# A change to a kernel

A Trainium2 kernel in Tile for eight cores. Each change is traced through the code before it is run; then its result is given, and at the end why.

## The inputs

From the reference program:

~~~python
kernel_name = 'mk_conv_preact_d1_conv_nchw128_cfd58e'
_drawn_inputs = setup_float32
def setup_float32(seed: int = 0):
    np.random.seed(seed)
    _w = jnp.asarray
    def _rec_inputs():
        import jax
        import jax.numpy as jnp
        _gk = jax.random.key(0)
        x = -0.0003929 + 0.9999 * jax.random.normal(jax.random.fold_in(_gk, 1), (2, 128, 256, 256), jnp.float32)
        return x
    x = _rec_inputs()
    def _L0_conv_setup():
        import jax, jax.numpy as jnp
        import numpy as np
        BS = 4
        NH = 8
        DH = 32
        DIN = 128
        DOUT = 128
        H = 256
        W = 256
        B = 2
        key = jax.random.key(0)
        k1, k2, k3 = jax.random.split(key, 3)
        x = jax.random.normal(k1, (B, DIN, H, W), jnp.float32)
        w_in = jax.random.normal(k2, (3 * NH * DH, DIN), jnp.float32) * 0.05
        b_in = jnp.full((3 * NH * DH,), 0.01, jnp.float32)
        w_out = jax.random.normal(k3, (DOUT, NH * DH), jnp.float32) * 0.05
        b_out = jnp.full((DOUT,), 0.01, jnp.float32)
        d = jnp.abs(jnp.arange(4 * BS, dtype=jnp.float32) - 2 * BS) ** 2.0
        vals = 1.0 / 16.0 * (d[:, None] + d[None, :]).reshape(-1)
        pce = jnp.tile(vals[None, :], (NH, 1)).astype(jnp.float32)
        return {'x': x, 'w_in': w_in, 'b_in': b_in, 'w_out': w_out, 'b_out': b_out, 'pce': pce}
    _L0_conv_all = _L0_conv_setup()
    _L0_conv_in = {k: v for k, v in _L0_conv_all.items() if k in ('w_in', 'b_in', 'w_out', 'b_out', 'pce', )}
    del _L0_conv_all
    return {
        "x": x,
        "L0_conv_w_in": _L0_conv_in["w_in"],
        "L0_conv_b_in": _L0_conv_in["b_in"],
        "L0_conv_w_out": _L0_conv_in["w_out"],
        "L0_conv_b_out": _L0_conv_in["b_out"],
        "L0_conv_pce": _L0_conv_in["pce"],
    }
def setup_float32(seed=0):
    import zlib
    import numpy as np
    out = dict(_drawn_inputs(seed))
    spreads = {'L0_conv_b_in': (0.009999999776482582, 0.2), 'L0_conv_b_out': (0.009999999776482582, 0.2)}
    factors = {}
    for name, (base, spread) in spreads.items():
        noise = np.random.default_rng([zlib.crc32(name.encode()), seed]).standard_normal(out[name].shape)
        drawn = base * np.exp(spread * noise) if base else spread * noise
        out[name] = jnp.asarray(drawn.astype(out[name].dtype))
    for name, factor in factors.items():
        out[name] = (out[name] * factor).astype(out[name].dtype)
    return out
def setup_inputs():
    return {k: jnp.asarray(v).astype(jnp.bfloat16) for k, v in setup_float32(0).items()}
~~~

## The kernel

This version passes the check below. Parts that the changes do not touch are left out, as marked.

~~~python
import numpy as np
import ml_dtypes
import concourse.bass as bass
from concourse import mybir
from concourse.replica_groups import get_cc_xor_peer_info
BF = mybir.dt.bfloat16
F32 = mybir.dt.float32
ACT = mybir.ActivationFunctionType
ALU = mybir.AluOpType
AX = mybir.AxisListType
NBF = ml_dtypes.bfloat16
POOL = mybir.EngineType.Pool
def input_shard_spec():
    return {}
def tables():
    ident = np.eye(128, dtype=np.float32)
    ones = np.zeros((128, 32), np.float32)
    for p in range(128):
        ones[p, p // 16] = 1.0
    sel = np.zeros((128, 2, 128), np.float32)
    for s in range(4):
        for a in range(8):
# ... lines 23 to 33 left out
def slow_path(tc, ins, out, xpad, vmap, cbf, grp_d):
# ... lines 35 to 37 left out
    QS = 1.0 / float(np.sqrt(32.0))
# ... lines 39 to 41 left out
    ):
        wraw = cp.tile([128, 6, 128], BF, name="s_wraw")
        nc.sync.dma_start(out=wraw[:], in_=w_in[:, :].rearrange("(n p) c -> p n c", p=128))
        woraw = cp.tile([128, 256], BF, name="s_woraw")
        nc.sync.dma_start(out=woraw[:], in_=w_out[:, :])
        cb = cp.tile([128, 416], BF, name="s_cb")
        nc.sync.dma_start(out=cb[:], in_=cbf[:, :])
        ident = cb[:, 0:128]
        grp = cp.tile([128, 128], F32, name="s_grp")
        nc.sync.dma_start(out=grp[:], in_=grp_d[0, :, 16:144])
        bb = cp.tile([128, 8], BF, name="s_bb")
        nc.sync.dma_start(out=bb[:, 0:6].unsqueeze(2), in_=b_in[:].rearrange("(n p o) -> p n o", p=128, o=1))
        nc.sync.dma_start(out=bb[:, 6:7], in_=b_out[:].rearrange("(p o) -> p o", o=1))
        raw = cp.tile([128, 192], BF, name="s_raw")
# ... lines 56 to 61 left out
        nb = cp.tile([128, 12, 12], F32, name="s_nb")
# ... lines 63 to 65 left out
        zt = cp.tile([128, 1056], BF, name="s_zt")
        nc.vector.memset(zt[:], 0.0)
        onerow = cp.tile([128, 128], BF, name="s_one")
        nc.vector.memset(onerow[:], 1.0)
        qbd = cp.tile([128, 2, 128], BF, name="s_qbd")
        nc.vector.memset(qbd[:], 0.0)
        wT = cp.tile([128, 8, 128], BF, name="s_wT")
        for i in range(8):
            tp = pp.tile([128, 128], BF, tag="s_a", name=f"s_tp{i}")
            nc.tensor.transpose(tp[:], wraw[:, i, :] if i < 6 else woraw[:, 128 * (i - 6):128 * (i - 5)], ident)
            nc.vector.tensor_copy(wT[:, i, :], tp[:])
        for b in range(2):
# ... lines 78 to 82 left out
            bst = cp.tile([128, 128, 6], F32, tag="s_bst", name=f"s_bst{b}")
            for q in range(8):
                xc = cp.tile([128, 32, 256], BF, tag="s_xc", name=f"s_xc{b}_{q}")
# ... lines 86 to 88 left out
            mv = cp.tile([128, 2], F32, tag="s_mv", name=f"s_mv{b}")
            nc.vector.bn_aggr(mv[:], bst[:].rearrange("p a b -> p (a b)"))
            sq = cp.tile([128, 1], F32, tag="s_sq", name=f"s_sq{b}")
            nc.vector.tensor_tensor(sq[:], mv[:, 0:1], mv[:, 0:1], op=ALU.mult)
            nc.vector.tensor_tensor(mv[:, 1:2], mv[:, 1:2], sq[:], op=ALU.add)
            gp = pp.tile([128, 2], F32, tag="s_a", name=f"s_gp{b}")
            nc.tensor.matmul(gp[:], grp[:], mv[:], start=True, stop=True)
            gm = cp.tile([128, 2], F32, tag="s_gm", name=f"s_gm{b}")
# ... lines 97 to 100 left out
            rs = cp.tile([128, 1], F32, tag="s_rs", name=f"s_rs{b}")
            nc.scalar.activation(rs[:], gm[:, 1:2], ACT.Ln)
            nc.scalar.activation(rs[:], rs[:], ACT.Exp, scale=-0.5)
            mh = cp.tile([128, 2], BF, tag="s_mh", name=f"s_mh{b}")
            nc.vector.tensor_copy(mh[:, 0:1], gm[:, 0:1])
            nc.vector.tensor_tensor(mh[:, 1:2], gm[:, 0:1], mh[:, 0:1], op=ALU.subtract)
            wS = cp.tile([128, 6, 128], BF, tag="s_wS", name=f"s_wS{b}")
            nc.vector.tensor_scalar(wS[:, 0:2, :], wT[:, 0:2, :], rs[:], QS, op0=ALU.mult, op1=ALU.mult)
            nc.vector.tensor_scalar(wS[:, 2:6, :], wT[:, 2:6, :], rs[:], None, op0=ALU.mult)
            bqv = cp.tile([128, 4], F32, tag="s_bqv", name=f"s_bqv{b}")
            for i, (wi, sc) in enumerate([(0, QS), (1, QS), (4, 1.0), (5, 1.0)]):
                nc.vector.tensor_scalar(bqv[:, i:i + 1], bb[:, wi:wi + 1], sc, None, op0=ALU.mult)
                bp = pp.tile([128, 2], F32, tag="s_a", name=f"s_bp{b}{i}")
# ... lines 114 to 116 left out
            bvb = cp.tile([128, 2], BF, tag="s_bvb", name=f"s_bvb{b}")
            nc.vector.tensor_copy(bvb[:], bqv[:, 2:4])
            yb = pp.tile([128, 1], F32, tag="s_a", name=f"s_yb{b}")
            for hg in range(2):
                nc.tensor.matmul(yb[:], wT[:, 6 + hg, :], bvb[:, hg:hg + 1], start=hg == 0, stop=hg == 1)
            bo = cp.tile([128, 1], F32, tag="s_bo", name=f"s_bo{b}")
            nc.vector.tensor_tensor(bo[:], yb[:], bb[:, 6:7], op=ALU.add)
            with tc.For_i(0, 256, 4) as i:
                with tc.For_i(0, 256, 4) as j:
                    xw = cp.tile([128, 12, 12], BF, tag="s_xw", name=f"s_xw{b}")
                    nc.sync.dma_start(out=xw[:], in_=xp[:, bass.ds(i, 12), bass.ds(j, 12)])
                    vm = cp.tile([128, 12, 12], BF, tag="s_vm", name=f"s_vm{b}")
# ... lines 129 to 131 left out
                    kp = pp.tile([128, 2, 144], F32, tag="s_k", name=f"s_kp{b}")
                    qp = pp.tile([128, 2, 16], F32, tag="s_a", name=f"s_qp{b}")
# ... lines 134 to 136 left out
                    kw = cp.tile([128, 2, 144], BF, tag="s_kw", name=f"s_kw{b}")
# ... lines 138 to 144 left out
                    sc = pp.tile([128, 144], F32, tag="s_s", name=f"s_sc{b}")
# ... lines 146 to 150 left out
                    s = cp.tile([128, 144], F32, tag="s_sb", name=f"s_sb{b}")
                    nc.vector.tensor_tensor(s[:], sc[:], nb[:].rearrange("p a b -> p (a b)"), op=ALU.add)
                    mx = cp.tile([128, 2], F32, tag="s_mx", name=f"s_mx{b}")
                    nc.vector.tensor_reduce(mx[:, 0:1], s[:], axis=AX.X, op=ALU.max)
                    nc.vector.tensor_scalar(s[:], s[:], mx[:, 0:1], None, op0=ALU.subtract)
                    p_ = cp.tile([128, 144], F32, tag="s_p", name=f"s_p{b}")
                    nc.scalar.activation(p_[:], s[:], ACT.Exp, accum_out=mx[:, 1:2])
                    nc.vector.reciprocal(mx[:, 1:2], mx[:, 1:2])
                    pb = cp.tile([128, 144], BF, tag="s_pb", name=f"s_pb{b}")
                    nc.vector.tensor_scalar(pb[:], p_[:], mx[:, 1:2], None, op0=ALU.mult)
                    t1 = pp.tile([128, 2, 128], BF, tag="s_t", name=f"s_t{b}")
                    nc.tensor.transpose(t1[:, 0, :], pb[:, 0:128], ident)
                    nc.tensor.transpose(t1[0:16, 1, :], pb[:, 128:144], ident)
                    pT = cp.tile([128, 2, 128], BF, tag="s_pT", name=f"s_pT{b}")
                    nc.vector.tensor_copy(pT[:, 0, :], t1[:, 0, :])
                    nc.vector.tensor_copy(pT[0:16, 1, :], t1[0:16, 1, :])
                    vp = pp.tile([128, 2, 256], F32, tag="s_v", name=f"s_vp{b}")
# ... lines 168 to 170 left out
                    vw = cp.tile([128, 2, 256], BF, tag="s_vw", name=f"s_vw{b}")
                    nc.scalar.activation(vw[:, 0, :], vp[:, 0, :], ACT.Copy)
                    nc.scalar.activation(vw[0:16, 1, :], vp[0:16, 1, :], ACT.Copy)
                    op = pp.tile([128, 2, 64], F32, tag="s_o", name=f"s_o{b}")
                    for hg in range(2):
                        f = slice(128 * hg, 128 * hg + 128)
                        c = slice(64 * hg, 64 * hg + 64)
                        nc.tensor.matmul(op[:, hg], vw[:, 0, f], pT[:, 0, c], start=True, stop=False)
                        nc.tensor.matmul(op[:, hg], vw[0:16, 1, f], pT[0:16, 1, c], start=False, stop=True)
                    on = cp.tile([128, 2, 16], BF, tag="s_on", name=f"s_on{b}")
                    for a in range(4):
                        pr = slice(32 * a, 32 * a + 32)
                        nc.vector.tensor_copy(on[pr, :, :], op[pr, :, 16 * a:16 * a + 16])
                    y = pp.tile([128, 4, 4], F32, tag="s_y", name=f"s_y{b}")
# ... lines 185 to 188 left out
                    yo = cp.tile([128, 4, 4], BF, tag="s_yo", name=f"s_yo{b}")
                    nc.vector.scalar_tensor_tensor(yo[:], y[:], bo[:], xq, op0=ALU.add, op1=ALU.add)
                    nc.sync.dma_start(out=out[b, :, bass.ds(i, 4), bass.ds(j, 4)], in_=yo[:])
def kernel(tc, ins, outs):
    nc = tc.nc
# ... lines 194 to 200 left out
    xpad = [nc.dram_tensor(f"xpad{b}", [128, 264, 264], BF) for b in range(2)]
    land = [nc.dram_tensor(f"landing{i}", [128, 256, 256], BF) for i in range(2)]
    QS = 1.0 / float(np.sqrt(32.0))
    keep = tc.sbuf_pool(name="keep", bufs=1)
    verdict = keep.__enter__().tile([1, 1], mybir.dt.int32, name="verdict")
    with (
        tc.sbuf_pool(name="const", bufs=1) as cp,
        tc.sbuf_pool(name="work", bufs=2) as wp,
        tc.psum_pool(name="ps", bufs=1) as pp,
        tc.tile_pool(name="vd", bufs=3, space=bass.MemoryType.DRAM) as dp,
    ):
        nc.scalar.preload_act_table_set("natural_log_exp_and_others")
        SP, PE, AC, DV = (mybir.EngineType.SP, mybir.EngineType.PE, mybir.EngineType.Activation, mybir.EngineType.DVE)
        order = tc.manual_schedule(engines={PE, AC, DV, POOL, SP})
        order.__enter__()
        wraw = cp.tile([128, 6, 128], BF, name="wraw")
        nc.scalar.dma_start(out=wraw[:], in_=w_in[:, :].rearrange("(n p) c -> p n c", p=128))
        woraw = cp.tile([128, 256], BF, name="woraw")
        nc.scalar.dma_start(out=woraw[:], in_=w_out[:, :])
        cb = cp.tile([128, 416], BF, name="cb")
        nc.scalar.dma_start(out=cb[:], in_=cbf[:, :])
        ident, ones, sel = cb[:, 0:128], cb[:, 128:160], cb[:, 160:416].rearrange("p (g d) -> p g d", g=2)
        bb = cp.tile([128, 8], BF, name="bb")
        nc.gpsimd.dma_start(out=bb[:, 0:6].unsqueeze(2), in_=b_in[:].rearrange("(n p o) -> p n o", p=128, o=1))
        nc.gpsimd.dma_start(out=bb[:, 6:7], in_=b_out[:].rearrange("(p o) -> p o", o=1))
        pt = cp.tile([128, 205], BF, name="pt")
        for wa in range(4):
            src = bass.AP(pce.tensor if hasattr(pce, "tensor") else pce, 16 * wa, [[256, 8], [1, 4], [1, 205]])
            nc.gpsimd.dma_start(out=pt[wa:128:4, :], in_=src)
        pid = nc.sync.partition_id()
        xb = [cp.tile([128, 256, 40], BF, name=f"xb{b}") for b in range(2)]
        xv = [t[:, :, :] for t in xb]
        xrow = x.rearrange("b c h w -> b c (h w)")
        def xload(b, row, n):
            nc.sync.dma_start(
                out=xv[b][:, row:row + n, :],
                in_=xrow[b, :, bass.ds(32 * pid + (256 * row - 4), 256 * n)].rearrange("c (h w) -> c h w", w=256)[:, :, 0:40],
            )
        def xload_ends(b):
            for c, n, src in ((4, 32, 32 * pid), (0, 4, 4 * ((63 * pid) // 8)), (36, 4, 4 * (63 - (63 * (7 - pid)) // 8))):
                nc.sync.dma_start(out=xv[b][:, 0:256:255, c:c + n], in_=x[b, :, 0:256:255, bass.ds(src, n)])
        NKB, NVB = 3, 4
        kbd = [cp.tile([128, 2, 40, 4, 16], BF, name=f"kbd{i}") for i in range(NKB)]
        vbd = [cp.tile([128, 40, 128], BF, name=f"vbd{i}") for i in range(NVB)]
        SH = [(0, 2560), (2560, 2560), (5120, 2048), (7168, 1024)]
        spare = [kbd[2][:].rearrange("p g j h k -> p (g j h k)"), vbd[3][:].rearrange("p a b -> p (a b)")]
        share = [spare[q // 2][:, (SH[q][0] % 5120):(SH[q][0] % 5120) + SH[q][1]] for q in range(4)]
        for q in range(4):
            nc.sync.dma_start(out=share[q], in_=xrow[0, :, bass.ds(8192 * pid + SH[q][0], SH[q][1])])
        xload(0, 1, 31)
        xload(0, 32, 32)
        xload_ends(0)
        coret = cp.tile([128, 144], F32, name="coret")
        nc.sync.dma_start(out=coret[:].unsqueeze(1), in_=core_d[bass.ds(pid, 1), :, :].rearrange("a p f -> p a f"))
        corec, grp = coret[:, 0:16], coret[:, 16:144]
        nc.vector.memset(kbd[0][:], 0.0)
# ... lines 257 to 259 left out
        wT = cp.tile([128, 6, 128], BF, name="wT")
        woT = cp.tile([128, 2, 128], BF, name="woT")
        for i in range(8):
            tp = pp.tile([128, 128], BF, tag="m", bufs=3, name=f"tp{i}")
            src = wraw[:, i, :] if i < 6 else woraw[:, 128 * (i - 6):128 * (i - 5)]
            nc.tensor.transpose(tp[:], src, ident)
            nc.scalar.activation(wT[:, i, :] if i < 6 else woT[:, i - 6, :], tp[:], ACT.Copy)
        bst = cp.tile([128, 16, 6], F32, name="bst")
        def stat(b, k):
            nc.vector.bn_stats(bst[:, k, :], xv[b][:, 16 * k:16 * k + 16, 4:36])
        def moments(mine, n=16):
            nc.vector.bn_aggr(mine[:], bst[:, 0:n].rearrange("p a b -> p (a b)"))
            nc.vector.tensor_tensor(msq[:], mine[:, 0:1], mine[:, 0:1], op=ALU.mult)
            nc.vector.tensor_tensor(mine[:, 1:2], mine[:, 1:2], msq[:], op=ALU.add)
        asum = cp.tile([128, 2, 6], F32, name="asum")
        junk = wp.tile([128, 512], BF, tag="stg", name="junk")
# ... lines 276 to 286 left out
        ept = cp.tile([128, 205], BF, name="ept")
        nc.scalar.activation(ept[:], pt[:], ACT.Exp, scale=-1.0)
        def warm(k):
            wt = pp.tile([128, 2, 512], F32, tag="s", name="warm")
            for _ in range(k):
                nc.tensor.matmul(wt[:, 0, :], wT[:, 0, :], kbd[0][:].rearrange("p g j h k -> p (g j h k)")[:, 0:512], start=True, stop=True)
        warm(36)
        mine = [cp.tile([128, 2], F32, name=f"mine{b}") for b in range(2)]
        every = [cp.tile([128, 8, 2], F32, name=f"every{b}") for b in range(2)]
        msq = cp.tile([128, 1], F32, name="msq")
        moments(mine[0], 10)
        adev = cp.tile([128, 2], F32, name="adev")
        nc.vector.tensor_reduce(adev[:], asum[:], axis=AX.X, op=ALU.add)
        nc.vector.tensor_scalar(adev[:], adev[:], 1.0 / 8192.0, None, op0=ALU.mult)
        nc.vector.scalar_tensor_tensor(mine[0][:], mine[0][:], 5120.0 / 8192.0, adev[:], op0=ALU.mult, op1=ALU.add)
        with tc.collective(replica_groups=[list(range(8))], shared_outs=[every[0][:]], sems=1) as cc:
            cc.remote_dma_broadcast_einops(every[0][:], mine[0][:], remote_sem=cc.sems[0], repeat="R p f -> S p R f")
            nc.gpsimd.memset(xv[0][:, 64, 0:1], 0.0)
            cc.wait_inc(cc.sems[0], 16, acquire=[every[0][:]])
        for row, n in ((64, 32), (96, 32), (128, 64), (192, 63)):
            xload(0, row, n)
        t2 = cp.tile([128, 3, 3, 4, 4], BF, name="t2")
        ev = ept[:]
# ... lines 310 to 312 left out
        eb = cp.tile([128, 3, 3, 8, 16], BF, name="eb")
        CG = [1, 2, 0]
        for g in range(3):
            for dh in range(3):
                r0 = (CG[g] - dh) % 3
                n = len(range(r0, 8, 3))
                nc.gpsimd.tensor_copy(
                    eb[:, g, :, r0:8:3, :],
                    t2[:, :, dh].rearrange("p u a w -> p u (a w)").unsqueeze(2).to_broadcast([128, 3, n, 16]),
                )
        for k, row in enumerate((0, 7)):
            nc.gpsimd.tensor_scalar(eb[:, 2, :, row, :], eb[:, 2, :, row, :], corec[:, 8 + k:9 + k], None, op0=ALU.mult)
        nc.gpsimd.memset(kbd[2][:], 0.0)
        nc.gpsimd.memset(vbd[2][:], 0.0)
        wl = [(0, QS), (1, QS), (4, 1.0), (5, 1.0)]
        bqvs = [cp.tile([128, 4], F32, name=f"bqv{b}") for b in range(2)]
        wSs = [cp.tile([128, 6, 128], BF, name=f"wS{b}") for b in range(2)]
        mbs = [cp.tile([128, 2], BF, name=f"mb{b}") for b in range(2)]
        bos = [cp.tile([128, 1], F32, name=f"bo{b}") for b in range(2)]
        for b in range(2):
            for i, (wi, sc) in enumerate(wl):
                nc.vector.tensor_scalar(bqvs[b][:, i:i + 1], bb[:, wi:wi + 1], sc, None, op0=ALU.mult)
        st = cp.tile([128, 2], F32, name="st")
        mv = cp.tile([128, 2], F32, name="mv")
        var = cp.tile([128, 1], F32, name="var")
        sd = cp.tile([128, 1], F32, name="sd")
        rs = cp.tile([128, 1], F32, name="rs")
        bvb = cp.tile([128, 2], BF, name="bvb")
        gps = {}
        def scale_stats(b):
            nc.vector.tensor_reduce(st[:], every[b][:].rearrange("p r f -> p f r"), axis=AX.X, op=ALU.add)
            gp = pp.tile([128, 2], F32, tag="m", bufs=3, name=f"gp{b}")
            nc.tensor.matmul(gp[:], grp, st[:], start=True, stop=True)
            gps[b] = gp
            if b == 0:
                warm(8)
        def scale_weights(b):
            gp = gps[b]
            nc.vector.tensor_scalar(mv[:], gp[:], 1.0 / 32.0, None, op0=ALU.mult)
            nc.vector.tensor_tensor(var[:], mv[:, 0:1], mv[:, 0:1], op=ALU.mult)
            nc.vector.tensor_tensor(var[:], mv[:, 1:2], var[:], op=ALU.subtract)
            nc.vector.tensor_scalar(var[:], var[:], 0.0, 1e-5, op0=ALU.max, op1=ALU.add)
            nc.vector.tensor_copy(mbs[b][:, 0:1], mv[:, 0:1])
            nc.vector.tensor_tensor(mbs[b][:, 1:2], mv[:, 0:1], mbs[b][:, 0:1], op=ALU.subtract)
            nc.scalar.activation(sd[:], var[:], ACT.Ln)
            nc.scalar.activation(rs[:], sd[:], ACT.Exp, scale=-0.5)
            nc.vector.tensor_scalar(wSs[b][:, 4:6, :], wT[:, 4:6, :], rs[:], None, op0=ALU.mult)
            nc.vector.tensor_scalar(wSs[b][:, 0:2, :], wT[:, 0:2, :], rs[:], QS, op0=ALU.mult, op1=ALU.mult)
            nc.vector.tensor_scalar(wSs[b][:, 2:4, :], wT[:, 2:4, :], rs[:], None, op0=ALU.mult)
        pgood = cp.tile([128, 2], F32, name="pgood")
        psq = cp.tile([128, 205], F32, name="psq")
        nc.vector.tensor_tensor(psq[:], pt[:], pt[:], op=ALU.mult)
        nc.vector.tensor_reduce(pgood[:, 1:2], psq[:], axis=AX.X, op=ALU.max)
        nc.vector.tensor_scalar(pgood[:, 0:1], pgood[:, 1:2], 400.0, None, op0=ALU.is_le)
        def biases(b, part):
            bqv = bqvs[b]
            for i in part:
                bp = pp.tile([128, 2], F32, tag="m", bufs=3, name=f"bp{b}{i}")
                nc.tensor.matmul(bp[:], wSs[b][:, wl[i][0], :], mbs[b][:], start=True, stop=True)
                for k in range(2):
                    nc.vector.tensor_tensor(bqv[:, i:i + 1], bqv[:, i:i + 1], bp[:, k:k + 1], op=ALU.subtract)
        def out_bias(b):
            nc.vector.tensor_copy(bvb[:], bqvs[b][:, 2:4])
            yb = pp.tile([128, 1], F32, tag="m", bufs=3, name=f"yb{b}")
            for hg in range(2):
                nc.tensor.matmul(yb[:], woT[:, hg, :], bvb[:, hg:hg + 1], start=hg == 0, stop=hg == 1)
            nc.vector.tensor_tensor(bos[b][:], yb[:], bb[:, 6:7], op=ALU.add)
        scale_stats(0)
        scale_weights(0)
        qr = cp.tile([128, 2, 16, 128], BF, name="qr")
        vd = [nc.dram_tensor(f"vd{b}", [64, 10, 16, 256], BF) for b in range(2)]
        wvs = [w[:, 4:6, :].rearrange("p a b -> p (a b)") for w in wSs]
        def mt(name):
            return pp.tile([128, 512], F32, tag="m", bufs=3, name=name)
        kns = {}
        def kpart(n, hg, a, eng=None, ceng=None):
            b, t = divmod(n, 16)
            if n not in kns:
                kns[n] = wp.tile([128, 2, 4, 160], BF, tag="kn", name=f"kn{n}")
            kn = kns[n]
            ps = mt(f"kp{n}_{hg}{a}")
            for jj in range(2):
                c0 = 16 * t + 8 * a + 4 * jj
                nc.tensor.matmul(
                    ps[:, 160 * jj:160 * jj + 160].rearrange("p (i h w) -> p h i w", w=4, h=4),
                    wSs[b][:, 2 + hg, :],
                    xv[b][:, c0:c0 + 4, :].rearrange("p h (i w) -> p h i w", w=4),
                    start=True, stop=True,
                )
            dst = kn[:, hg, 2 * a:2 * a + 2].rearrange("p j k -> p (j k)")
            if eng == "act":
                nc.scalar.activation(dst, ps[:, 0:320], ACT.Copy)
            else:
                nc.vector.tensor_copy(dst, ps[:, 0:320])
            if a == 1:
                kb = kbd[n % NKB]
# ... lines 409 to 413 left out
        def qproj(n):
            b, t = divmod(n, 16)
            s0 = 4 * (n % 4)
            for hg in range(2):
                ps = mt(f"qp{n}_{hg}")
                nc.tensor.matmul(
                    ps[:].rearrange("p (j w h) -> p j w h", j=4, h=4), wSs[b][:, hg, :],
                    xv[b][:, 16 * t:16 * t + 16, 4:36].rearrange("p (j h) w -> p j w h", h=4),
                    start=True, stop=True,
                )
                nc.scalar.activation(qr[:, hg, s0:s0 + 4, :].rearrange("p j k -> p (j k)"), ps[:], ACT.Identity, bias=bqvs[b][:, hg:hg + 1])
        vns = {}
        def vpart(b, i, half, a, eng="dve"):
            if a == 0:
                vns[(b, i, half)] = wp.tile([128, 4, 256], BF, tag="vn", name=f"vn{b}_{i}_{half}")
            vn = vns[(b, i, half)]
            ps = mt(f"vp{b}_{i}_{half}{a}")
            for k in range(2):
                nc.tensor.matmul(
                    ps[:, 256 * k:256 * k + 256],
                    xv[b][:, 128 * half:128 * half + 128, 4 * i + 2 * a + k],
                    wvs[b], start=True, stop=True,
                )
            dst = vn[:, 2 * a:2 * a + 2].rearrange("p a b -> p (a b)")
            if eng == "act":
                nc.scalar.activation(dst, ps[:], ACT.Copy)
            else:
                nc.vector.tensor_copy(dst, ps[:])
            if a == 1:
                vwrite(b, i, half, vn[:])
        def vwrite(b, i, half, vn):
            nc.sync.dma_start(
                out=vd[b][32 * half:32 * half + 32, i, :, :].rearrange("j (h w) f -> j h (w f)", w=4),
                in_=vn.rearrange("p w f -> p (w f)"),
            )
        vst = {}
        def vramp(i):
            if i < 5:
                vn = wp.tile([128, 4, 256], BF, tag="p", bufs=10, name=f"vn{i}_r")[:]
            elif i < 9:
                if i % 2:
                    vst[i // 2] = wp.tile([128, 2, 4, 256], BF, tag="stg", name=f"vst{i}")
                vn = vst[(i - 1) // 2 if i % 2 == 0 else i // 2][:, (i - 1) % 2]
            else:
                vn = wp.tile([128, 4, 256], BF, tag="vn", name=f"vn{i}_r")[:]
            dst = vn.rearrange("p a b -> p (a b)")
            def mms(out, ks):
                for z, k in enumerate(ks):
                    nc.tensor.matmul(out[:, 256 * z:256 * z + 256], xv[0][:, 0:128, 4 * i + k], wvs[0], start=True, stop=True)
            for z in range(2):
                ps = mt(f"vr{i}_{z}")
                mms(ps, (2 * z, 2 * z + 1))
                if z:
                    nc.scalar.activation(dst[:, 512:1024], ps[:], ACT.Copy)
                else:
                    nc.vector.tensor_copy(dst[:, 512 * z:512 * z + 512], ps[:])
            vwrite(0, i, 0, vn)
        def vload(n, two=False):
            b, t = divmod(n, 16)
            vb = vbd[n % NVB]
            for a in range(8):
                (nc.scalar if two and a % 2 else nc.sync).dma_start(
                    out=vb[16 * a:16 * a + 16, :, 32 * (a % 4):32 * (a % 4) + 32],
                    in_=vd[b][4 * t:4 * t + 4, :, :, 32 * a:32 * a + 32].rearrange("j i k f -> k (j i) f"),
                )
        pu = {}
        pend = []
        def flush_mult():
            while pend:
                pend.pop(0)()
        def score_col(b, j):
            psa = pp.tile([128, 2, 512], F32, tag="s", name=f"sc{b}_{j}")
            psb = pp.tile([128, 512], F32, tag="sb", name=f"sd{b}_{j}")
            pt_ = wp.tile([128, 3, 3, 128], BF, tag="p", bufs=10, name=f"p{b}_{j}")
            n = 16 * b + j // 4
            u0, u1 = (1 if j == 0 else 0), (2 if j == 63 else 3)
            cols = []
            lo, hi = j - 1 + u0, j - 1 + u1
            while lo < hi:
                e = min(hi, (lo // 16 + 1) * 16)
                cols.append((lo, e))
                lo = e
            for g in range(3):
                for i in range(CG[g], 10, 3):
                    r0, r1 = max(0, i - 2), min(7, i) + 1
                    for lo, e in cols:
                        ua = lo - (j - 1)
                        for hg in range(2):
                            nc.tensor.matmul(
                                (psa[:, g] if g < 2 else psb[:])[64 * hg:64 * hg + 64, 0:384].rearrange("p (u k) -> p u k", u=3)[:, ua:ua + e - lo, 16 * r0:16 * r1],
                                kbd[n % NKB][:, hg, (j % 4) * 10 + i, :, :].rearrange("p h k -> p (h k)"),
                                qr[:, hg, lo % 16:lo % 16 + e - lo, 16 * r0:16 * r1],
                                start=True, stop=True,
                            )
            pv = pt_[:, :, u0:u1, :].rearrange("p s u k -> p s (u k)")
            ev_ = eb[:, :, u0:u1].rearrange("p s u r k -> p s (u r k)")
            nc.scalar.activation(pv[:, 0:2], psa[:, :, 128 * u0:128 * u1], ACT.Exp)
            nc.scalar.activation(pv[:, 2], psb[:, 128 * u0:128 * u1], ACT.Exp)
            flush_mult()
            pend.append(lambda: nc.vector.tensor_tensor(pv, pv, ev_, op=ALU.mult))
            pu[(b, j)] = pt_
        def pslot(b, j, g):
            return pu[(b, j)], g
        ssb = {}
        Rs = {}
        def sums(n):
            flush_mult()
            b, t = divmod(n, 16)
            ss = mt(f"ss{n}")
            A = [[(2, g), (5, g)] for g in range(3)]
            B = [[(3, g), (0, g)] for g in range(3)]
            C = [[(1, g), (4, g)] for g in range(3)]
# ... lines 526 to 528 left out
            for k, z in enumerate(rest):
                lists[k % 4] += z
            lists = [[(jj, g) for jj, g in z if 0 <= 4 * t - 1 + jj < 64] for z in lists]
            for k in range(max(map(len, lists))):
                for s in range(4):
                    if k >= len(lists[s]):
                        continue
                    jj, g = lists[s][k]
                    j = 4 * t - 1 + jj
                    c0, c1 = max(4 * t, j - 1), min(4 * t + 3, j + 1) + 1
                    p_, sl = pslot(b, j, g)
                    u0 = c0 - (j - 1)
                    nc.tensor.matmul(
                        ss[32 * s:32 * s + 32, 128 * (c0 - 4 * t):128 * (c1 - 4 * t)],
                        ones,
                        p_[:, sl, u0:u0 + c1 - c0, :].rearrange("p u k -> p (u k)"),
                        start=k == 0, stop=k == len(lists[s]) - 1, skip_group_check=True,
                    )
            ssb[n] = wp.tile([128, 512], BF, tag="ssb", name=f"ssb{n}")
            nc.scalar.activation(ssb[n][:], ss[:], ACT.Copy, accum_out=acc[:, 0, n:n + 1])
        Ls = {}
        def sumb(n):
            Ls[n] = wp.tile([128, 2, 512], F32, tag="L", bufs=1, name=f"L{n}")
            for hg in range(2):
                sp = mt(f"sp{n}_{hg}")
                nc.tensor.matmul(sp[:], sel[:, hg, :], ssb[n][:], start=True, stop=True)
                nc.scalar.activation(Ls[n][:, hg], sp[:], ACT.Ln)
        def recip(n):
            Rs[n] = wp.tile([128, 2, 512], BF, tag="R", bufs=2, name=f"R{n}")
            nc.scalar.activation(Rs[n][:], Ls[n][:], ACT.Exp, scale=-1.0, accum_out=acc[:, 1, n:n + 1])
        Os = {}
        Ons = {}
        def avpart(n, jj):
            b, t = divmod(n, 16)
            j = 4 * t - 1 + jj
            if not 0 <= j < 64:
                return
            first, last = (0 if t else 1), (5 if t < 15 else 4)
            if jj == first:
                Os[n] = pp.tile([128, 2, 512], F32, tag="O", bufs=1, name=f"O{n}")
            Ov = Os[n][:].rearrange("p g (j k) -> p g j k", j=4)
            for i in range(10):
                g = CG.index(i % 3)
                c0, c1 = max(4 * t, j - 1), min(4 * t + 3, j + 1) + 1
                r0, r1 = max(0, i - 2), min(7, i) + 1
                p_, sl = pslot(b, j, g)
                u0 = c0 - (j - 1)
                vb = vbd[(16 * b + j // 4) % NVB]
                for hg in range(2):
                    nc.tensor.matmul(
                        Ov[:, hg, c0 - 4 * t:c1 - 4 * t, 16 * r0:16 * r1],
                        vb[64 * hg:64 * hg + 64, (j % 4) * 10 + i, :],
                        p_[64 * hg:64 * hg + 64, sl, u0:u0 + c1 - c0, 16 * r0:16 * r1],
                        start=jj == first and i == 0, stop=jj == last and i == 9, skip_group_check=True,
                    )
            if jj == last:
                flush_mult()
                Ons[n] = wp.tile([128, 2, 512], BF, tag="On", name=f"On{n}")
                nc.vector.tensor_tensor(Ons[n][:], Os[n][:], Rs[n][:], op=ALU.mult)
        stg = {}
        sizes = [4, 4, 4, 2, 2, 2, 2, 2, 2, 2] + [1] * 6
        first_of = [sum(sizes[:k]) for k in range(len(sizes))]
        def piece(n):
            gi = max(k for k in range(len(sizes)) if first_of[k] <= n)
            return gi, n - first_of[gi], sizes[gi]
        def place(gi):
            t, w = first_of[gi], sizes[gi]
            return t // 16, 16 * (t % 16), 16 * w
        copied = [0]
        def ready(n):
            gi, _, w = piece(copied[0])
            return copied[0] < 32 and first_of[gi] + w <= n - 1
        def copy_next():
            gi, q, _ = piece(copied[0])
            copy(gi, q, q + 1)
            copied[0] += 1
        def yout(n):
            b, t = divmod(n, 16)
            y = mt(f"y{n}")
            for hg in range(2):
                nc.tensor.matmul(
                    y[:].rearrange("p (j h w) -> p j h w", j=4, h=4), woT[:, hg, :],
                    Ons[n][:, hg].rearrange("p (j w h) -> p j h w", j=4, h=4),
                    start=hg == 0, stop=hg == 1,
                )
            gi, q, w = piece(n)
            if q == 0:
                stg[gi] = wp.tile([128, 16 * w, 32], BF, tag="stg", name=f"stg{gi}")
            nc.vector.scalar_tensor_tensor(
                stg[gi][:, 16 * q:16 * q + 16, :], y[:].rearrange("p (h w) -> p h w", w=32), bos[b][:],
                xv[b][:, 16 * t:16 * t + 16, 4:36], op0=ALU.add, op1=ALU.add,
            )
        def peer(arm):
            return get_cc_xor_peer_info(arm.logical, arm.logical % 8, node_id_4=arm.node_id_4)
        acc = cp.tile([128, 2, 32], F32, name="acc")
        flags = cp.tile([128, 8], F32, name="flags")
        myflag = cp.tile([128, 1], F32, name="myflag")
        nc.gpsimd.memset(flags[:], 1.0)
        with tc.collective(
            replica_groups=[list(range(8))],
            shared_outs=[l[:, :, :] for l in land] + [every[1][:], flags[:]], sems=len(sizes) + 2,
        ) as cc:
            def fan_in(arm):
                return sum(
                    bin(get_cc_xor_peer_info(arm.logical + k, k, node_id_4=arm.node_id_4).peer_dma_mask).count("1")
                    for k in range(1, 8)
                )
            def send(gi):
                b, h, n = place(gi)
                for arm in tc.SwitchCoreId([POOL, SP], n=128):
                    r = arm.logical % 8
                    if r == 0:
                        nc.sync.dma_start(out=land[b][:, h:h + n, 0:32], in_=stg[gi][:])
                        cc.wait_inc(cc.sems[gi], fan_in(arm), acquire=[land[b][:, h:h + n, 32:256]])
                    else:
                        pi = peer(arm)
                        cc.remote_dma(
                            land[b][:, h:h + n, 32 * r:32 * r + 32], stg[gi][:], remote_sem=cc.sems[gi],
                            pid=pi.peer_pid, routing_id=pi.peer_routing_id, dma_engine_mask=pi.peer_dma_mask,
                        )
            def copy(gi, k0, k1):
                b, h, n = place(gi)
                for arm in tc.SwitchCoreId([SP], n=128):
                    if arm.logical % 8 == 0:
                        nc.sync.dma_start(
                            out=out[b, :, h + 16 * k0:h + 16 * k1, :], in_=land[b][:, h + 16 * k0:h + 16 * k1, :]
                        )
            def send_flag():
                good = cp.tile([128, 2, 32], F32, name="good")
                nc.vector.tensor_scalar(good[:], acc[:], 1e12, None, op0=ALU.is_lt)
                nc.vector.tensor_reduce(myflag[:], good[:].rearrange("p a b -> p (a b)"), axis=AX.X, op=ALU.min)
                for arm in tc.SwitchCoreId([POOL], n=128):
                    r = arm.logical % 8
                    if r == 0:
                        nc.gpsimd.tensor_copy(flags[:, 0:1], myflag[:])
                        cc.wait_inc(cc.sems[-1], fan_in(arm), acquire=[flags[:]])
                    else:
                        pi = peer(arm)
                        cc.remote_dma(
                            flags[:, r:r + 1], myflag[:], remote_sem=cc.sems[-1],
                            pid=pi.peer_pid, routing_id=pi.peer_routing_id, dma_engine_mask=pi.peer_dma_mask,
                        )
            def units(n):
                if n > 31:
                    return []
                b, t = divmod(n, 16)
                return [(b, j) for j in range(0 if t == 0 else 4 * t + 1, min(4 * t + 4, 63) + 1)]
            if True:
                todo = [(0, i, 1) for i in range(10)] + [(1, i, h) for h in range(2) for i in range(10)]
                def kq(n, ceng):
                    qproj(n)
                    for hg in range(2):
                        for a in range(2):
                            kpart(n, hg, a, "act" if a else "dve", ceng)
# ... lines 683 to 702 left out
                for n in range(32):
                    us = units(n + 1)
                    if n == 0:
                        for row, k in ((1, 63), (64, 64)):
                            xload(1, row, k)
                        xload_ends(1)
                    if n == 1:
                        for row, k in ((128, 64), (192, 63)):
                            xload(1, row, k)
                    c = {1: (0, 3), 2: (3, 6), 3: (6, 10), 4: (10, 13), 5: (13, 16)}.get(n)
                    bns = list(range(*c)) if c else []
                    if n == 6:
                        moments(mine[1])
                        cc.remote_dma_broadcast_einops(every[1][:], mine[1][:], remote_sem=cc.sems[-2], repeat="R p f -> S p R f")
                    if n == 7:
                        cc.wait_inc(cc.sems[-2], 16, acquire=[every[1][:]])
                    nv = (2, 2, 1, 1, 2, 2, 0, 0, 2, 2, 2, 2, 1, 1, 1, 1, 1, 1, 1, 1, 2, 2)[n] if n < 22 else 0
                    vs = [todo.pop(0) for _ in range(min(nv, len(todo)))]
                    pk = n + 3 < 32
                    K = [(lambda hg=hg, a=a: kpart(n + 3, hg, a)) if pk else None for hg in range(2) for a in range(2)]
                    V = [(lambda v=v, a=a: vpart(*v, a, "act" if a and n < 6 else "dve")) for v in vs for a in range(2)]
                    V += [None] * (4 - len(V))
                    A = [(lambda jj=jj: avpart(n, jj)) if n >= 0 else None for jj in range(6)]
                    on = n >= 0
                    extra = {}
                    if n == 0:
                        extra = {1: [lambda: biases(0, (2, 3))], 3: [lambda: out_bias(0)]}
                    if n == 7:
                        extra = {1: [lambda: scale_stats(1)], 2: [lambda: scale_weights(1)]}
                    if 8 <= n <= 11:
                        extra = {3: [lambda: biases(1, (n - 8,))]}
                    if n == 13:
                        extra = {2: [lambda: out_bias(1)]}
                    Q = [lambda: qproj(n + 3)] if pk else []
                    AV = [[a] if a else [] for a in A]
                    KP = [[k] if k else [] for k in K]
                    VP = [[v] if v else [] for v in V]
                    SM = [lambda: sums(n)]
                    SB = [lambda: sumb(n)]
                    YO = [lambda: yout(n - 1)] if n >= 1 else []
                    RC = [lambda: recip(n)]
                    periods = [
                        KP[0] + KP[1] + SM,
                        VP[2] + VP[3] + AV[0] + AV[1] + AV[2],
                        KP[2] + SB + YO + RC,
                        KP[3] + VP[0] + VP[1] + AV[3] + AV[4] + AV[5] + Q,
                    ]
                    if len(us) == 5:
                        score_col(*us.pop(0))
                    for k, fills in enumerate(periods):
                        if k < len(us):
                            score_col(*us[k])
                        for f in fills + extra.get(k, []):
                            f()
                        if bns:
                            stat(1, bns.pop(0))
                        if k == 2:
                            if n >= 1:
                                gi, q, w = piece(n - 1)
                                if q == w - 1:
                                    send(gi)
                            for _ in range(2 if n in (13, 20, 22, 28) else 1):
                                if ready(n):
                                    copy_next()
                    if n >= 0 and n + 3 < 32:
                        vload(n + 3)
                    if n == 31:
                        send_flag()
                flush_mult()
                yout(31)
                while copied[0] < 31:
                    copy_next()
                send(len(sizes) - 1)
                copy_next()
        mv4 = cp.tile([128, 4], F32, name="mv4")
        nc.vector.tensor_reduce(mv4[:, 0:1], flags[:], axis=AX.X, op=ALU.min)
        nc.vector.tensor_tensor(mv4[:, 0:1], mv4[:, 0:1], pgood[:, 0:1], op=ALU.min)
        nc.vector.memset(mv4[:, 1:2], 1.0)
        cnt = pp.tile([1, 1], F32, tag="m", bufs=3, name="cnt")
        nc.tensor.matmul(cnt[:], mv4[:, 0:1], mv4[:, 1:2], start=True, stop=True)
        nc.vector.tensor_copy(verdict[:], cnt[:])
        order.__exit__(None, None, None)
    ok = nc.values_load(verdict[0:1, 0:1], min_val=0, max_val=128)
    with tc.If(ok < 128):
        slow_path(tc, ins, out, xpad, vmap, cbf, core_d)
    keep.__exit__(None, None, None)
~~~

## The check

Each version is built for the chip and then run in the instruction-level simulator with its race detector on. The run must end, and the outputs must be finite and agree with the reference within bounds. A version can fail by a data race, a semaphore race, a deadlock, NaN or inf, wrong values, a read of memory that it has not written, or a refusal by the build. The simulator fills memory that was never written with NaN and refuses most reads of bytes that still belong to an earlier tile. Tile gives a tile its slot at its first write; tiles of one tag take their slots in the order in which the code first writes them, while other ready work may be reordered; a deadlock over slots is found when the kernel is built. The race detector takes semaphore waits and drains, with what follows from them, as order. Queue order serves between TensorE's matmuls and transposes, except in the row-tile case below; on another engine it does not order a compute instruction's write after an earlier compute instruction's read, whatever the distance. It also counts as data races, when nothing orders them, two engines on one PSUM bank and 32-partition quadrant, reads included; two matmuls from different row tiles of one tiling mode into one bank and quadrant; and two Pool instructions in which different Q7 cores both read or both write the same 16 partitions, the cores being counted from each operand's start partition. A wait on an engine's compute instruction covers its earlier compute instructions. Most reads of SBUF or PSUM bytes last written under another tensor's name are refused, padding included.

## Change 1, to the kernel above

~~~diff
--- before.py
+++ after.py
@@ -583,8 +583,12 @@
                     )
             if jj == last:
                 flush_mult()
-                Ons[n] = wp.tile([128, 2, 512], BF, tag="On", name=f"On{n}")
-                nc.vector.tensor_tensor(Ons[n][:], Os[n][:], Rs[n][:], op=ALU.mult)
+            halves = (2,) if n < 31 else {3: (0,), 4: (1,)}.get(jj, ())
+            for z in halves if n == 31 or jj == last else ():
+                f = slice(0, 512) if z == 2 else slice(256 * z, 256 * z + 256)
+                if z != 1:
+                    Ons[n] = wp.tile([128, 2, 512], BF, tag="On", name=f"On{n}")
+                nc.vector.tensor_tensor(Ons[n][:, :, f], Os[n][:, :, f], Rs[n][:, :, f], op=ALU.mult)
         stg = {}
         sizes = [4, 4, 4, 2, 2, 2, 2, 2, 2, 2] + [1] * 6
         first_of = [sum(sizes[:k]) for k in range(len(sizes))]
@@ -602,21 +606,27 @@
             gi, q, _ = piece(copied[0])
             copy(gi, q, q + 1)
             copied[0] += 1
-        def yout(n):
+        slot = cp.tile([128, 2, 16, 256], BF, name="slot")
+        def yout(n, z=None):
             b, t = divmod(n, 16)
-            y = mt(f"y{n}")
+            r0, rn = (0, 16) if z is None else (8 * z, 8)
+            y = mt(f"y{n}_{r0}")
             for hg in range(2):
                 nc.tensor.matmul(
-                    y[:].rearrange("p (j h w) -> p j h w", j=4, h=4), woT[:, hg, :],
-                    Ons[n][:, hg].rearrange("p (j w h) -> p j h w", j=4, h=4),
+                    y[:, 0:32 * rn].rearrange("p (j h w) -> p j h w", j=rn // 4, h=4), woT[:, hg, :],
+                    Ons[n][:, hg, 32 * r0:32 * (r0 + rn)].rearrange("p (j w h) -> p j h w", j=rn // 4, h=4),
                     start=hg == 0, stop=hg == 1,
                 )
             gi, q, w = piece(n)
-            if q == 0:
-                stg[gi] = wp.tile([128, 16 * w, 32], BF, tag="stg", name=f"stg{gi}")
+            if n >= 30:
+                dst = slot[:, n - 30, r0:r0 + rn, 0:32]
+            else:
+                if q == 0:
+                    stg[gi] = wp.tile([128, 16 * w, 32], BF, tag="stg", name=f"stg{gi}")
+                dst = stg[gi][:, 16 * q:16 * q + 16, :]
             nc.vector.scalar_tensor_tensor(
-                stg[gi][:, 16 * q:16 * q + 16, :], y[:].rearrange("p (h w) -> p h w", w=32), bos[b][:],
-                xv[b][:, 16 * t:16 * t + 16, 4:36], op0=ALU.add, op1=ALU.add,
+                dst, y[:, 0:32 * rn].rearrange("p (h w) -> p h w", w=32), bos[b][:],
+                xv[b][:, 16 * t + r0:16 * t + r0 + rn, 4:36], op0=ALU.add, op1=ALU.add,
             )
         def peer(arm):
             return get_cc_xor_peer_info(arm.logical, arm.logical % 8, node_id_4=arm.node_id_4)
@@ -626,7 +636,7 @@
         nc.gpsimd.memset(flags[:], 1.0)
         with tc.collective(
             replica_groups=[list(range(8))],
-            shared_outs=[l[:, :, :] for l in land] + [every[1][:], flags[:]], sems=len(sizes) + 2,
+            shared_outs=[l[:, :, :] for l in land] + [every[1][:], flags[:], slot[:, :, :, 32:256]], sems=len(sizes) + 3,
         ) as cc:
             def fan_in(arm):
                 return sum(
@@ -645,6 +655,20 @@
                         cc.remote_dma(
                             land[b][:, h:h + n, 32 * r:32 * r + 32], stg[gi][:], remote_sem=cc.sems[gi],
                             pid=pi.peer_pid, routing_id=pi.peer_routing_id, dma_engine_mask=pi.peer_dma_mask,
+                        )
+            def finish_rows(n, r0, rn, sem):
+                for arm in tc.SwitchCoreId([POOL, SP], n=128):
+                    r = arm.logical % 8
+                    if r == 0:
+                        cc.wait_inc(sem, fan_in(arm), acquire=[slot[:, n - 30, r0:r0 + rn, 32:256]])
+                        h = 16 * (n - 16) + r0
+                        nc.sync.dma_start(out=out[1, :, h:h + rn, :], in_=slot[:, n - 30, r0:r0 + rn, :])
+                    else:
+                        pi = peer(arm)
+                        cc.remote_dma(
+                            slot[:, n - 30, r0:r0 + rn, 32 * r:32 * r + 32], slot[:, n - 30, r0:r0 + rn, 0:32],
+                            remote_sem=sem, pid=pi.peer_pid, routing_id=pi.peer_routing_id,
+                            dma_engine_mask=pi.peer_dma_mask,
                         )
             def copy(gi, k0, k1):
                 b, h, n = place(gi)
@@ -741,11 +765,17 @@
                     SB = [lambda: sumb(n)]
                     YO = [lambda: yout(n - 1)] if n >= 1 else []
                     RC = [lambda: recip(n)]
+                    H0 = []
+                    if n == 31:
+                        def h0():
+                            yout(31, 0)
+                            finish_rows(31, 0, 8, cc.sems[len(sizes) - 1])
+                        H0 = [h0]
                     periods = [
                         KP[0] + KP[1] + SM,
                         VP[2] + VP[3] + AV[0] + AV[1] + AV[2],
                         KP[2] + SB + YO + RC,
-                        KP[3] + VP[0] + VP[1] + AV[3] + AV[4] + AV[5] + Q,
+                        KP[3] + VP[0] + VP[1] + AV[3] + H0 + AV[4] + AV[5] + Q,
                     ]
                     if len(us) == 5:
                         score_col(*us.pop(0))
@@ -759,21 +789,19 @@
                         if k == 2:
                             if n >= 1:
                                 gi, q, w = piece(n - 1)
-                                if q == w - 1:
+                                if n == 31:
+                                    finish_rows(30, 0, 16, cc.sems[gi])
+                                elif q == w - 1:
                                     send(gi)
+                        if k == 0:
                             for _ in range(2 if n in (13, 20, 22, 28) else 1):
                                 if ready(n):
                                     copy_next()
                     if n >= 0 and n + 3 < 32:
                         vload(n + 3)
-                    if n == 31:
-                        send_flag()
-                flush_mult()
-                yout(31)
-                while copied[0] < 31:
-                    copy_next()
-                send(len(sizes) - 1)
-                copy_next()
+                yout(31, 1)
+                finish_rows(31, 8, 8, cc.sems[len(sizes)])
+                send_flag()
         mv4 = cp.tile([128, 4], F32, name="mv4")
         nc.vector.tensor_reduce(mv4[:, 0:1], flags[:], axis=AX.X, op=ALU.min)
         nc.vector.tensor_tensor(mv4[:, 0:1], mv4[:, 0:1], pgood[:, 0:1], op=ALU.min)
~~~

### Trace

1. Hunks in order.
 - avpart: for n = 31 the O·R multiply is split into columns 0:256 (after jj = 3) and 256:512 (after jj = 4). It touches Os (two banks), Rs and Ons.
 - yout: gains z, and for n ≥ 30 writes new tile `slot` [128, 2, 16, 256] BF in cp instead of stg.
 - collective: `slot[:, :, :, 32:256]` joins shared_outs, and sems becomes len(sizes)+3.
 - new finish_rows: peers write core 0's SBUF slot, and core 0 waits and stores to out.
 - H0 goes between AV[3] and AV[4] at n = 31.
 - copy_next moves from k == 2 to k == 0. At n = 31 finish_rows(30) replaces send. The tail loop is removed and send_flag goes last.

2. Is half 0 of O complete after jj = 3? For n = 31, t = 15, first = 0, last = 4. jj = 0..4 give j = 59..63. Column ranges `max(4 * t, j - 1)` to `min(4 * t + 3, j + 1)` are 60; 60–61; 60–62; 61–63; 62–63. Columns 60 and 61, O columns 0:256, receive nothing from j = 63. Half 0 is final at jj = 3.

3. Is the mid-group read legal? `stop` comes only at jj = 4, i = 9. The PSUM page of the Trainium skill says that hardware allows a synchronised read of a partial sum inside a group. The next matmuls carry start=False, so no bits are cleared; they add or first-write in columns 256:512.

4. Can DVE read a bank of O while PE writes it for jj = 4? Both halves of O share the two banks. PE order at n = 31 is avpart(31,3), the y31_0 matmuls, avpart(31,4). The y31_0 matmuls read Ons[31] columns 0:256, which the DVE multiply writes, so PE waits for that multiply before them and hence before jj = 4. Same-bank tracking within a tensor gives that order as well. The second multiply needs the jj = 4 results. Closed by H0's position together with the Ons dependency.

5. Other n in avpart: n = 0 has last = 5, halves = (2,), f = 0:512, so the multiply is as before. n = 15 has last = 4, and jj = 5 returns since j = 64. n = 31 with jj = 0..2 gives `()`. Ons[31] is created only for z = 0. Rs[31] is written by recip in period 2, ahead of AV[3]. `units(32)` is empty and sums(31) calls flush_mult, so no pending multiply touches p; dropping the tail flush loses nothing.

6. yout shapes. z = 0: r0 = 0, rn = 8; Ons columns 0:256 as j = 2, h = 4 gives w = 32; y[:, 0:256] likewise. z = 1: Ons 256:512, xv rows 248:256, slot rows 8:16. n = 30: all 16 rows, y[:, 0:512]. Each destination is [128, rn, 32]. Reads of y stop at 32·rn, so no unwritten PSUM is read. The engine is DVE with one PSUM input, which is legal.

7. Semaphore indices. first_of gives 26..31 for gi 10..15. There are 19 sems: 0..13 for send, 14 for n = 30, 15 for the first half of 31, `cc.sems[len(sizes)]` = 16 for the second, 17 = [-2] for every[1], 18 = [-1] for flags. No semaphore serves two transfers. Each wait but the one for every[1] is fan_in(arm), the sum of the seven peers' mask bits; on those semaphores each peer does one remote_dma per semaphore with that mask. The counts agree.

8. Does every row get stored without the tail loop? Ready requires first_of + w ≤ n − 1.
 - Pieces 0–3 go at n = 5–8 and 4–7 at 9–12.
 - n = 13 takes 8 and 9, 14 takes 10, 15 takes 11, then 16–19 take 12–15.
 - n = 20 takes 16 and 17 (18 ≤ 19); 21 takes 18; 22 takes 19 and the second try fails (22 ≤ 21 is false).
 - 23 and 24 take 20 and 21; 25 and 26 take 22 and 23; 27 takes 24.
 - n = 28 takes 25 and 26 (27 ≤ 27); 29 takes 27; 30 takes 28; 31 takes 29 (30 ≤ 30).
 copied ends at 30 exactly. finish_rows stores n = 30 at rows 224:240, and n = 31 at 240:248 and 248:256 of batch 1. Everything is covered once.

9. Does a copy precede its send? send(gi) comes at n = first + w, k = 2; the earliest copy is at n = first + w + 1, k = 0. For piece 29, send at n = 30 and copy at n = 31. The acquire on land stands before the read.

10. finish_rows bytes. Core 0 writes slot[..., 0:32] by DVE in yout; peer r writes 32r:32r+32, r = 1..7, filling 32:256 under the name slot. `cc.wait_inc(..., acquire=[slot[..., 32:256]])` is traced before the sync DMA that reads all 256, so the DMA depends on the wait and on yout. Peers read their own 0:32, which yout wrote immediately before. Rows of the three calls are disjoint, and nothing rewrites slot. Can a peer write before core 0's slot is available? The region is in shared_outs and cp has bufs=1, with no other tile in those bytes. The DMA waiting on another engine inside a SwitchCoreId arm is new in form (the old send had only disjoint accesses); the handling rests on the builder's dependency tracking.

11. Deadlock between cores? Core 0 waits for peers in finish_rows(30), H0, (31, 8), then flags. Peers issue remote DMAs in the same sequence and wait for nothing that core 0 sends after the n = 6 broadcast. On core 0 the PE and DVE path to y31_8 does not depend on Pool's waits or on the stores. Moving copy to k == 0 makes SP wait earlier, but only on sends already issued. No cycle.

12. send_flag. acc columns are complete after sums(31) and recip(31); the acquire of flags still precedes the mv4 reduction. slow_path's conditional follows as before.

13. Space: slot adds 2·16·256·2 = 16384 bytes. The visible cp large parts are xb 40960, kbd 30720, vbd 40960, qr 8192, slot 16384, wSs 3072, eb 2304, wraw and wT 1536 each, the others about 5.6 KB: about 151300. wp: stg 8192, kn 5120, vn 4096, p 23040, ssb 2048, L 4096, R 4096, On 4096 = 54784. The sum is about 206100 of about 212992, with under 1 KB for padding. Some 6 KB remain. Lines 257–259, 276–286 and 683–702 are left out, so an unseen tile there is not counted; the printed tiles fit.

14. Forecast. No printed line yields a fault. The riskiest access is core 0's SP read of slot 32:256 after remote writes, closed by the `wait_inc` with its acquire and full fan_in; next is the half read of O, closed by the Ons dependency ahead of AV[4]. Residual doubt is the space margin and the cross-engine wait inside the arm. The version is expected to pass.

Verdict before the run: it passes the check (chance of passing: 77 in 100).

### Result

The version was refused by the build.

~~~text
AssertionError: expected contiguous dims after the partition dim: ap=[[8192, 128], [256, 16], [1, 32]]
~~~

## Trying a fix

The message refuses an access pattern with partition step 8192, then 16 rows 256 elements apart, each of 32 elements. In `slot`, [128, 2, 16, 256], 2·16·256 = 8192, so this is a 16-row slice 32 wide, as the first call, `finish_rows(30, 0, 16, ...)`, hands to `remote_dma`. After the partition the dims leave holes: 256 is not 32. Destination and source have this same shape, so the message does not tell which was meant. The old `send` had a packed `stg` source and a strided DRAM destination. The repair must pack both SBUF sides, because packing one may leave the other refused. Putting the rank ahead of the rows does that with the same bytes and cures the two 8-row calls too. Core 0 must then restore the row order while storing, and the shared region becomes ranks 1:8.

~~~diff
--- before.py
+++ after.py
@@ -607,5 +607,5 @@
             copy(gi, q, q + 1)
             copied[0] += 1
-        slot = cp.tile([128, 2, 16, 256], BF, name="slot")
+        slot = cp.tile([128, 8, 2, 512], BF, name="slot")
         def yout(n, z=None):
             b, t = divmod(n, 16)
@@ -620,5 +620,5 @@
             gi, q, w = piece(n)
             if n >= 30:
-                dst = slot[:, n - 30, r0:r0 + rn, 0:32]
+                dst = slot[:, 0, n - 30, 32 * r0:32 * (r0 + rn)].rearrange("p (h w) -> p h w", w=32)
             else:
                 if q == 0:
@@ -637,5 +637,5 @@
         with tc.collective(
             replica_groups=[list(range(8))],
-            shared_outs=[l[:, :, :] for l in land] + [every[1][:], flags[:], slot[:, :, :, 32:256]], sems=len(sizes) + 3,
+            shared_outs=[l[:, :, :] for l in land] + [every[1][:], flags[:], slot[:, 1:8, :, :]], sems=len(sizes) + 3,
         ) as cc:
             def fan_in(arm):
@@ -658,14 +658,19 @@
                         )
             def finish_rows(n, r0, rn, sem):
+                c = slice(32 * r0, 32 * (r0 + rn))
                 for arm in tc.SwitchCoreId([POOL, SP], n=128):
                     r = arm.logical % 8
                     if r == 0:
-                        cc.wait_inc(sem, fan_in(arm), acquire=[slot[:, n - 30, r0:r0 + rn, 32:256]])
+                        cc.wait_inc(sem, fan_in(arm), acquire=[slot[:, 1:8, n - 30, c]])
                         h = 16 * (n - 16) + r0
-                        nc.sync.dma_start(out=out[1, :, h:h + rn, :], in_=slot[:, n - 30, r0:r0 + rn, :])
+                        for k in range(8):
+                            nc.sync.dma_start(
+                                out=out[1, :, h:h + rn, 32 * k:32 * k + 32],
+                                in_=slot[:, k, n - 30, c].rearrange("p (h w) -> p h w", w=32),
+                            )
                     else:
                         pi = peer(arm)
                         cc.remote_dma(
-                            slot[:, n - 30, r0:r0 + rn, 32 * r:32 * r + 32], slot[:, n - 30, r0:r0 + rn, 0:32],
+                            slot[:, r, n - 30, c], slot[:, 0, n - 30, c],
                             remote_sem=sem, pid=pi.peer_pid, routing_id=pi.peer_routing_id,
                             dma_engine_mask=pi.peer_dma_mask,
~~~

Both operands become one run of 512 or 256 elements per partition, so neither side can meet the contiguity refusal. Rank k lands in columns 32k to 32k+32, eight stores per call cover each row once, and `slot` still takes 16384 bytes. New risks are the eight stores inside one arm and later checks that the refusal hid: the space margin, the acquire of a strided SBUF region and the half read of O. The printed code shows no fault there. Chance of passing: 73 in 100.

The patched version passed the check.

The pass confirms that packed `slot` slices cure the fault. With both operands changed at once, it does not show which one the build refused. The patched version was not run on a chip. Landing in core 0's `slot` stays, but the single full-row store per call is given up for eight stores of 32-element rows. The other printed remote sends already take packed SBUF operands, so nothing else needs mending.

## Why change 1 failed

The rule comes from the message alone: the dims after the partition dim must be contiguous. It likely binds SBUF operands only, because the passing `send` writes the strided DRAM view `land[b][:, h:h + n, 32 * r:32 * r + 32]`. What protected `send` is its source `stg[gi][:]`, a whole tile whose rows of 32 lie back to back.

On a chip. The build refuses this version, so no program exists and nothing reaches a chip.

The trace in hindsight. Step 10 went wrong. It asked who writes the bytes of `slot` and when, and passed over "Peers read their own 0:32" without asking whether `cc.remote_dma` accepts that view. Step 6 checked operand legality only for the DVE instruction. The printed code gave a hint: each SBUF operand of a passing `cc.remote_dma` is contiguous after the partition dim (`stg[gi][:]`, `myflag[:]`, the one-element `flags[:, r:r + 1]`), and only the DRAM `land` view is strided.

Step 11 is also wrong in its premise. Here `cc.wait_inc` without `block_collective=True` executes nothing and holds no engine, so it is no Pool wait in `finish_rows`. Core 0's later reads or writes of the acquired buffers wait for the count. The store in the arm waits because it reads those bytes. Steps 10 and 14 call that a wait on another engine, but no engine runs `cc.wait_inc`. The store's wait for another engine of its core is the one for the DVE write of `yout`, and the DMA in the old `send` arm had such a wait too. What is new in form is that the arm reads bytes acquired in it.

Step 14's "No printed line yields a fault" is false: the `cc.remote_dma` call in `finish_rows` has the refused operands.

The recounts in steps 2, 7 and 8 hold.

To carry over. When a change gives `cc.remote_dma` an SBUF operand that is a slice of a wider tile, write out its access pattern and check that the dims after the partition dim are contiguous; a strided DRAM view that passes does not show that a strided SBUF view will.
